# Moving the out_w multiply of the attention output from VectorE to GpSimd, with matching placement in the scatter and prologue schedules

A Trainium2 kernel in raw Bass, reviewed for correctness before it was run.

## The reference

~~~python
import numpy as np
import jax
import jax.numpy as jnp
def _softmax(x, axis=-1):
    return jax.nn.softmax(x, axis=axis)
def _gelu(x):
    return jax.nn.gelu(x, approximate=True)
def _silu(x):
    return jax.nn.silu(x)
def _sigmoid(x):
    return jax.nn.sigmoid(x)
def _layernorm(x, axis=-1, eps=1e-05):
    m = jnp.mean(x, axis=axis, keepdims=True)
    v = jnp.var(x, axis=axis, keepdims=True)
    return (x - m) / jnp.sqrt(v + eps)
def _scatter_add(tgt, idx, src, axis=0):
    return tgt.at[idx].add(src)
def _segment_sum(src, seg, n):
    return jax.ops.segment_sum(src, seg, n)
kernel_name = 'mk_xattn_ffn_d1_seqx_r4_112bde'
def setup_inputs(seed: int=0):
    np.random.seed(seed)
    _w = jnp.asarray
    def _rec_inputs():
        import jax
        import jax.numpy as jnp
        _rk = jax.random.key(seed)
        x = -0.0005207 + 1.001 * jax.random.normal(jax.random.fold_in(_rk, 1), (32, 128, 256), jnp.float32)
        _lenS = 128 - jax.random.randint(jax.random.fold_in(_rk, 7), (32,), 0, max(1, 128 // 4) + 1, jnp.int32)
        _lenS2 = 128 - jax.random.randint(jax.random.fold_in(_rk, 8), (32,), 0, max(1, 128 // 4) + 1, jnp.int32)
        _ctx_1024P = jax.random.normal(jax.random.fold_in(_rk, 11), (32, 16, 256), jnp.float32)
        _ctx_1024c = jax.random.dirichlet(jax.random.fold_in(_rk, 511), 0.3 * jnp.ones((16,), jnp.float32), (32, 128))
        _ctx_1024t = jnp.einsum('bsk,bkd->bsd', _ctx_1024c, _ctx_1024P)
        _ctx_1024t = _ctx_1024t * jax.lax.rsqrt(jnp.mean(jnp.square(_ctx_1024t)) + 1e-12) * 0.953939
        ctx_1024 = -0.000514642 + 1.00011 * (_ctx_1024t + 0.3 * jax.random.normal(jax.random.fold_in(_rk, 611), (32, 128, 256), jnp.float32))
        return (x, ctx_1024)
    x, ctx_1024 = _rec_inputs()
    def _L0_xattn_setup():
        import jax, jax.numpy as jnp
        import numpy as np
        B, S, E, NH = (1, 512, 256, 8)
        DH = E // NH
        EPS = 1e-06
        LN_EPS = 1e-05
        key = jax.random.key(seed)
        ks = jax.random.split(key, 8)
        q = jax.random.normal(ks[0], (B, S, E), dtype=jnp.float32)
        k = jax.random.normal(ks[1], (B, S, E), dtype=jnp.float32)
        v = jax.random.normal(ks[2], (B, S, E), dtype=jnp.float32)
        scale = 1.0 / np.sqrt(3 * E)
        igate_w = jax.random.normal(ks[3], (NH, 3 * E), dtype=jnp.float32) * scale
        igate_b = jax.random.normal(ks[4], (NH,), dtype=jnp.float32) * 0.1
        fgate_w = jax.random.normal(ks[5], (NH, 3 * E), dtype=jnp.float32) * scale
        fgate_b = jnp.linspace(3.0, 6.0, NH, dtype=jnp.float32)
        out_w = 1.0 + 0.1 * jax.random.normal(ks[6], (E,), dtype=jnp.float32)
        return {'q': q, 'k': k, 'v': v, 'igate_w': igate_w, 'igate_b': igate_b, 'fgate_w': fgate_w, 'fgate_b': fgate_b, 'out_w': out_w}
    _L0_xattn_all = _L0_xattn_setup()
    _L0_xattn_in = {k: v for k, v in _L0_xattn_all.items() if k in ('igate_w', 'igate_b', 'fgate_w', 'fgate_b', 'out_w')}
    del _L0_xattn_all
    def _L0_ffn_setup():
        import jax, jax.numpy as jnp
        import numpy as np
        TOP_K = 2
        key = jax.random.key(seed)
        ks = jax.random.split(key, 6)
        B, S, D, F, E = (2, 512, 256, 1024, 8)
        sd = 1.0 / np.sqrt(D)
        sf = 1.0 / np.sqrt(F)
        return {'x': jax.random.normal(ks[0], (B, S, D), jnp.float32), 'gate_w': jax.random.normal(ks[1], (D, E), jnp.float32) * sd, 'w1': jax.random.normal(ks[2], (E, D, F), jnp.float32) * sd, 'b1': jax.random.normal(ks[3], (E, F), jnp.float32) * 0.01, 'w2': jax.random.normal(ks[4], (E, F, D), jnp.float32) * sf, 'b2': jax.random.normal(ks[5], (E, D), jnp.float32) * 0.01}
    _L0_ffn_all = _L0_ffn_setup()
    _L0_ffn_in = {k: v for k, v in _L0_ffn_all.items() if k in ('gate_w', 'w1', 'b1', 'w2', 'b2')}
    del _L0_ffn_all
    return {'x': x, 'ctx_1024': ctx_1024, 'L0_xattn_igate_w': _L0_xattn_in['igate_w'], 'L0_xattn_igate_b': _L0_xattn_in['igate_b'], 'L0_xattn_fgate_w': _L0_xattn_in['fgate_w'], 'L0_xattn_fgate_b': _L0_xattn_in['fgate_b'], 'L0_xattn_out_w': _L0_xattn_in['out_w'], 'L0_ffn_gate_w': _L0_ffn_in['gate_w'], 'L0_ffn_w1': _L0_ffn_in['w1'], 'L0_ffn_b1': _L0_ffn_in['b1'], 'L0_ffn_w2': _L0_ffn_in['w2'], 'L0_ffn_b2': _L0_ffn_in['b2']}
def reference(x, ctx_1024, L0_xattn_igate_w, L0_xattn_igate_b, L0_xattn_fgate_w, L0_xattn_fgate_b, L0_xattn_out_w, L0_ffn_gate_w, L0_ffn_w1, L0_ffn_b1, L0_ffn_w2, L0_ffn_b2):
    import jax
    import jax.numpy as jnp
    def _L0_xattn_ref(q, k, v, igate_w, igate_b, fgate_w, fgate_b, out_w):
        import jax, jax.numpy as jnp
        import numpy as np
        B, S, E, NH = (1, 512, 256, 8)
        DH = E // NH
        EPS = 1e-06
        LN_EPS = 1e-05
        Bq, Sq, Eq = q.shape
        nh = igate_b.shape[0]
        dh = Eq // nh
        gi = jnp.concatenate([q, k, v], axis=-1)
        ig = (gi @ igate_w.T + igate_b).transpose(0, 2, 1)
        fg = (gi @ fgate_w.T + fgate_b).transpose(0, 2, 1)
        qh = q.reshape(Bq, Sq, nh, dh).transpose(0, 2, 1, 3)
        kh = k.reshape(Bq, Sq, nh, dh).transpose(0, 2, 1, 3)
        vh = v.reshape(Bq, Sq, nh, dh).transpose(0, 2, 1, 3)
        log_f = jax.nn.log_sigmoid(fg)
        cs = jnp.cumsum(log_f, axis=-1)
        diff = cs[..., :, None] - cs[..., None, :]
        mask = jnp.tril(jnp.ones((Sq, Sq), dtype=bool))
        log_fg_mat = jnp.where(mask, diff, -jnp.inf)
        log_D = log_fg_mat + ig[..., None, :]
        max_log_D = jnp.max(log_D, axis=-1, keepdims=True)
        D = jnp.exp(log_D - max_log_D)
        qk = jnp.einsum('bhsd,bhtd->bhst', qh, kh) / jnp.sqrt(jnp.float32(dh))
        C = qk * D
        normalizer = jnp.maximum(jnp.abs(C.sum(-1, keepdims=True)), jnp.exp(-max_log_D))
        h = jnp.einsum('bhst,bhtd->bhsd', C / (normalizer + EPS), vh)
        mean = h.mean(-1, keepdims=True)
        var = ((h - mean) ** 2).mean(-1, keepdims=True)
        hn = (h - mean) / jnp.sqrt(var + LN_EPS)
        hn = hn * out_w.reshape(nh, dh)[None, :, None, :]
        return hn.transpose(0, 2, 1, 3).reshape(Bq, Sq, Eq)
    def _L0_ffn_ref(x, gate_w, w1, b1, w2, b2):
        import jax, jax.numpy as jnp
        import numpy as np
        TOP_K = 2
        B, S, D = x.shape
        T = B * S
        xf = x.reshape(T, D)
        gate_scores = jax.nn.softmax(xf @ gate_w, axis=-1)
        topk_scores, topk_idx = jax.lax.top_k(gate_scores, TOP_K)
        topk_scores = topk_scores / jnp.sum(topk_scores, axis=-1, keepdims=True)
        h = jax.nn.gelu(jnp.einsum('td,edf->etf', xf, w1) + b1[:, None, :], approximate=False)
        y = jnp.einsum('etf,efd->etd', h, w2) + b2[:, None, :]
        tok = jnp.arange(T)
        y_sel = y[topk_idx.T, tok[None, :]]
        out = jnp.einsum('kt,ktd->td', topk_scores.T, y_sel)
        return out.reshape(B, S, D)
    x = x + _L0_xattn_ref(_layernorm(x, axis=-1), ctx_1024, ctx_1024, L0_xattn_igate_w, L0_xattn_igate_b, L0_xattn_fgate_w, L0_xattn_fgate_b, L0_xattn_out_w)
    x = x + _L0_ffn_ref(_layernorm(x, axis=-1), L0_ffn_gate_w, L0_ffn_w1, L0_ffn_b1, L0_ffn_w2, L0_ffn_b2)
    return x
_drawn_inputs = setup_inputs
def setup_inputs(seed=0):
    import zlib
    import numpy as np
    out = dict(_drawn_inputs(seed))
    spreads = {}
    factors = {'L0_xattn_igate_b': 64.0, 'L0_ffn_b1': 8.0, 'L0_ffn_b2': 8.0}
    for name, (base, spread) in spreads.items():
        noise = np.random.default_rng([zlib.crc32(name.encode()), seed]).standard_normal(out[name].shape)
        drawn = base * np.exp(spread * noise) if base else spread * noise
        out[name] = jnp.asarray(drawn.astype(out[name].dtype))
    for name, factor in factors.items():
        out[name] = (out[name] * factor).astype(out[name].dtype)
    return out
~~~

## The kernel before

This version passed the check below.

Parts that the change does not touch are left out, as marked.

~~~python
from contextlib import ExitStack
import concourse.bass as bass
from concourse import mybir
ALU = mybir.AluOpType
ACT = mybir.ActivationFunctionType
AX = mybir.AxisListType.X
F32 = mybir.dt.float32
F16 = mybir.dt.float16
BF16 = mybir.dt.bfloat16
I32 = mybir.dt.int32
P = 128
R = 2 * P
EPS = 1e-6
LN_EPS = 1e-5
BIG = 1e30
HUGE = 1e20
W_SCALE = 64.0
class Chain:
    def __init__(self, sem, per_step):
        self.sem, self.per_step, self.base, self.n = sem, per_step, 0, 0
    def begin(self, step, n=0):
        self.base, self.n = step * self.per_step, n
# ... lines 23 to 32 left out
def build(nc, x, ctx_in, igate_w, igate_b, fgate_w, fgate_b, out_w, gate_w, w1, b1, w2, b2, out):
    NB, S, D = x.shape
    NH = igate_b.shape[0]
    DH = D // NH
    HG = P // DH
    KC = D // P
    NE, _, F = w1.shape
    FC = F // P
    SB = 4
    NSTEP = NB // SB
    T = NB * S
    G = SB * NH
    QK_SCALE = float(DH) ** -0.5
    assert S == P and D == KC * P and NH == KC * HG and NSTEP % 2 == 0
    NT = (2 * T + NE * (R - 1)) // R
    NBIG = 2 * T // R
    NV = 2 * NE
    REGION = T + R
    PAD_ROW = NE * REGION
    TABLE = PAD_ROW + R
    ROW = D + P // 8
    F_TOK, F_REV, F_LESS, F_SECOND = D, D + 1, D + 2, D + 3
    LOOP_TURNS = (NBIG - 3) // 4
    EARLY = 13
    EARLY_STEPS = 5
    LATE = NT - EARLY
    LATE_BIG = NBIG - EARLY
    assert NT == NBIG + NE - 1 and R == 2 * P and NE % 2 == 0
    LOOP_FIRST = EARLY // 4
    assert EARLY_STEPS * SB * S * 2 // R - (NE - 1) >= EARLY and EARLY == 4 * LOOP_FIRST + 1
    HALVES = ((0, 0), (0, 1), (1, 0))
    DVE_NEXT, DVE_GATES, DVE_HERE, DVE_LAST, ACT_NEXT, ACT_HERE, ACT_LAST = 11, 2, 8, 8, 1, 1, 1
    DVE_CHOOSE, DVE_RECORDS = 9, 7
    DVE_SPLIT = 3
# ... lines 67 to 70 left out
    table = nc.dram_tensor("expert_rows", (TABLE, ROW), F32, kind="Internal").ap()
    w1_dram = w1.rearrange("e (k p) f -> (e k) p f", p=P)
    w2_dram = w2.rearrange("e (h c p) d -> (e h) p c d", h=2, p=P)
    NPIECE = NE * 4
    PW = 1024
    assert NPIECE == NB and F == PW and FC * D == 2 * PW
    with ExitStack() as ctx:
        def sb(name, shape, dt=F32):
            return ctx.enter_context(nc.sbuf_tensor(name, shape, dt))
        def sem(name):
            return ctx.enter_context(nc.semaphore(name))
# ... lines 82 to 90 left out
        E = sb("decay_slots", [P, SB, NH, P])
# ... lines 92 to 190 left out
        ps_s = ctx.enter_context(nc.psum_tensor("scores", [P, HG, 512], F32))
        ps_h = ctx.enter_context(nc.psum_tensor("pv", [P, 512], F32))
        ps_m = ctx.enter_context(nc.psum_tensor("gate_bank", [P, 512], F32))
        ps_x = ctx.enter_context(nc.psum_tensor("route_bank", [P, 512], F32))
        ps_t = ctx.enter_context(nc.psum_tensor("turn_bank", [P, 512], F32))
# ... lines 196 to 201 left out
        ps_tot = ps_x[:, 128:128 + NE]
        s_held = sem("held")
        s_const = sem("const_in")
        s_b2 = sem("b2_in")
# ... lines 206 to 241 left out
        s_xb = sem("xf_scale_ready")
        s_ho = sem("h_scaled")
        s_hw = sem("h_weighted")
        s_qn = sem("q_normed")
        s_vc = sem("v_ready")
# ... lines 247 to 288 left out
        SCATTERED = SB * 16
# ... lines 290 to 298 left out
        NEXT_LAST, LAST = divmod(NSTEP - 2, 2), divmod(NSTEP - 1, 2)
        SLOTS_FULL = [(EARLY_STEPS + 1 - n) // 2 for n in range(2)]
        SLOT = (R // P) * ROW
# ... lines 302 to 309 left out
        yo = [v_last[:, b * 2 * D:(b + 1) * 2 * D].rearrange("p (b d) -> p b d", d=D) for b in range(2)]
        yo += [work[:, 2 * b:2 * b + 2, :] for b in range(2)]
        low_homes = [xfn[:, :, :, :].rearrange("p a j w -> p (a j w)")[:, s * 1024:(s + 1) * 1024].bitcast(F16)
                     for s in range(2)]
# ... lines 314 to 316 left out
        NLOW = len(w1_low)
        ps_xt = ps_t
        ps_y = (ps_h, ps_m)
        FQ = FC // 4
# ... lines 321 to 337 left out
        class Turn:
            def __init__(self, i, u):
                self.i, self.u = i, u
                self.t = u if isinstance(i, int) and i == 0 else i * 4 + u
            def rows(self, ahead):
                return P if isinstance(self.t, int) and self.t + ahead >= NBIG else R
            def slot(self, ahead):
                return (self.u + ahead) % 4
# ... lines 346 to 353 left out
        with nc.Block() as block:
            @block.sync
            def _(sp):
                def consts():
                    sp.dma_start(gwr, gate_w.rearrange("(k p) e -> p k e", p=P)).then_inc(s_const, 16)
                    sp.dma_start(outw[:, :], out_w.partition_broadcast(P)).then_inc(s_const, 16)
                    for a, gate in ((0, igate_b), (1, fgate_b)):
                        sp.dma_start(graw[:, a, :], gate.partition_broadcast(P)).then_inc(s_const, 16)
                def weights(step, n):
                    g, half, q = number(step), n % 2, n // 2
                    if n >= 2 or some(step, 1):
                        sp.wait_ge(s_lo, g * 4 + (n - 1))
                        sp.sem_inc(s_held, 1)
                    dst = stage[:, half, :]
                    if half:
                        dst = dst.rearrange("p (c d) -> p c d", d=D)
                    sp.dma_start(dst, (w1_dram, w2_dram)[half][g * 2 + q]).then_inc(s_w[half], 16)
                def load_x(step):
                    g = number(step)
                    if some(step, 1):
                        sp.wait_ge(s_tq, g * SB)
                        sp.sem_inc(s_held, 1)
                    sp.dma_start(xin[:, :, :], xs_dram[g]).then_inc(s_x, 16)
                def load_ctx(step):
                    g = number(step)
                    if some(step, 1):
                        sp.wait_ge(s_tq, g * SB)
                        sp.sem_inc(s_held, 1)
                        sp.wait_ge(s_vm, g * 2)
                        sp.sem_inc(s_held, 1)
                    sp.dma_start(ctxb[:, :, :], ctx_dram[g]).then_inc(s_ctx, 16)
                def load_residual(step):
                    g = number(step)
                    if some(step, 1):
                        sp.wait_ge(s_xf, g * SB)
                        sp.sem_inc(s_held, 1)
                        sp.wait_ge(s_xo, g * 16)
                        sp.sem_inc(s_held, 1)
                    sp.dma_start(xres[:, :, :], xs_dram[g]).then_inc(s_xr, 16)
                def write_x1(step):
                    g = number(step)
                    sp.wait_ge(s_x1, g + 1)
                    sp.sem_inc(s_held, 1)
                    sp.dma_start(out_dram[g], xres[:, :, :]).then_inc(s_xo, 16)
                def body(last, step, nxt, after):
# ... lines 399 to 413 left out
                def clear(row):
                    sp.dma_start(table[row, :].rearrange("(b p) w -> p b w", p=P),
                                 zeros.unsqueeze(1).broadcast_to([P, R // P, ROW])).then_inc(s_clear, 16)
                def first_steps():
                    load_x(S0)
# ... lines 419 to 460 left out
                def turn(tr, first, left):
                    if left > 4:
                        sp.wait_ge(s_xT, tr.t + 1)
                        sp.wait_ge(s_id, tr.t + 1)
                        load(tr, 4)
                    m = tr.t - (4 * LOOP_TURNS + 1) if isinstance(tr.t, int) else -1
                    if 0 <= m < NT - NBIG:
                        copy_low(m)
# ... lines 469 to 477 left out
                load(Turn(0, 0), 3)
                load_residual(LAST)
                sp.wait_ge(s_s, (NSTEP - 1) * SB)
                sp.dma_start(b2r, b2.partition_broadcast(P)).then_inc(s_b2, 16)
                next_rows(0)
                next_rows(1)
                next_rows(2)
                write_x1(LAST)
                for n in range(3, EARLY - 4):
                    next_rows(n)
# ... lines 488 to 505 left out
            def _(pool):
                pool.sem_inc(s_af, FREE0)
                pool.memset(ident[:, :], 0.0).then_inc(s_c0, 1)
                pool.memset(tri[:, :], 1.0).then_inc(s_c0, 1)
# ... lines 510 to 518 left out
                pool.affine_select(out=tri_s[:, :], in_=tri_s[:, :], compare_op=ALU.is_ge, fill=0.0,
                                   base=-1, pattern=[[1, P]], channel_multiplier=-1).then_inc(s_cp, 1)
                pool.memset(ones[:, :], 1.0).then_inc(s_cp, 1)
                pool.memset(low[:, :], -3e38).then_inc(s_cp, 1)
                pool.affine_select(out=never[:, :], in_=never[:, :], compare_op=ALU.is_ge, fill=-BIG,
                                   base=0, pattern=[[1, P]], channel_multiplier=-1).then_inc(s_cp, 1)
                for to, one in ((ident_h, 1.0), (minus_h, -1.0)):
                    pool.affine_select(out=to[:, :], in_=to[:, :], compare_op=ALU.not_equal, fill=one,
                                       base=0, pattern=[[-1, P]], channel_multiplier=1).then_inc(s_cp, 1)
                for n, (to, one) in enumerate(((pick, 1.0), (unpick, -1.0))):
                    for r in range(3):
                        if r:
                            pool.wait_ge(s_pick[n], r)
                        pool.affine_select(out=to[:, :], in_=to[:, :], compare_op=ALU.not_equal, fill=one,
                                           base=-G * r, pattern=[[-1, G]],
                                           channel_multiplier=1).then_inc(s_pick[n], 1)
                heads = meanw[:, :].rearrange("p (k e) -> p k e", k=HG)
                pool.affine_select(out=heads, in_=heads, compare_op=ALU.is_ge, fill=0.0, base=0,
                                   pattern=[[-DH, HG], [0, DH]], channel_multiplier=1).then_inc(s_mean, 1)
                pool.wait_ge(s_mean, 1)
                pool.affine_select(out=heads, in_=heads, compare_op=ALU.is_ge, fill=0.0, base=DH - 1,
                                   pattern=[[DH, HG], [0, DH]], channel_multiplier=-1).then_inc(s_cp, 1)
                for p in range(2):
                    pool.memset(vaug[:, p, :, :, DH:DH + 1], 1.0).then_inc(s_cp, 1)
                pool.iota(it_rev[:, :, :], [[0, SB], [-1, NE]], base=NE, channel_multiplier=0).then_inc(s_cp, 1)
                pool.iota(it_base[:, :], [[REGION, NE]], base=0, channel_multiplier=0).then_inc(s_cp, 1)
                pool.iota(tile_i[:, :], [[1, LATE]], base=0, channel_multiplier=0).then_inc(s_cp, 1)
                pool.memset(split_i[:, 0:LATE_BIG - 1], 0.0).then_inc(s_cp, 1)
                pool.iota(split_i[:, LATE_BIG - 1:LATE], [[1, NE // 2], [0, 2]], base=0,
                          channel_multiplier=0).then_inc(s_cp, 1)
                pool.memset(second_i[:, 0:LATE_BIG + 1], 0.0).then_inc(s_cp, 1)
                pool.iota(second_i[:, LATE_BIG + 1:LATE], [[0, NE // 2 - 1], [-P, 2]], base=P,
                          channel_multiplier=0).then_inc(s_cp, 1)
                pool.iota(past_i[:, :], [[P, R // P]], base=1, channel_multiplier=1).then_inc(s_cp, 1)
                for p in range(2):
                    pool.memset(xfn[:, p, :, D:ROW], 0.0).then_inc(s_cp, 1)
                def scatter(step):
                    g = number(step)
                    if some(step, 2):
                        for done in s_sc[step[1]]:
                            pool.wait_ge(done, step[0] * SCATTERED)
                            pool.sem_inc(s_held, 1)
                    else:
                        pool.wait_ge(s_cp, 21)
                    pool.iota(xfn[:, step[1], :, F_TOK].bitcast(I32), [[S, SB]], base=g * SB * S,
                              channel_multiplier=1).then_inc(s_tok, 1)
                    pool.wait_ge(s_tok, g + 1)
                    pool.wait_ge(s_rec, g + 1)
                    pool.sem_inc(s_held, 1)
                    for j in range(SB):
                        for k in range(2):
                            if j:
                                pool.wait_ge(s_sc[step[1]][k], step[0] * SCATTERED + j * 16)
                                pool.sem_inc(s_held, 1)
                            pool.indirect_dma_start(
                                table, bass.IndirectOffsetOnAxis(ap=sloti[:, step[1], j, k:k + 1], axis=0),
                                xfn[:, step[1], j, :], None, bounds_check=TABLE - 1,
                                oob_is_err=False).then_inc(s_sc[step[1]][k], 16)
                def body(last, step, nxt, after):
                    if last is not None:
                        scatter(last)
                def first_steps():
                    scatter(S0)
                first_steps()
                run_steps(body, pool)
                def add_rows(tr):
                    k = tr.slot(-1)
                    for b in range(tr.rows(-1) // P):
                        pool.wait_ge(s_y, tr.t * 2 + (Y0 - 1 + b))
                        pool.sem_inc(s_held, 1)
                        pool.indirect_dma_start(out_rows, bass.IndirectOffsetOnAxis(ap=ids[:, k, b:b + 1], axis=0),
                                                yo[k][:, b, :], None, bounds_check=T - 1, oob_is_err=False,
                                                compute_op=ALU.add).then_inc(s_add, 16)
                    halves = max(tr.t - NBIG, 0) if isinstance(tr.t, int) else 0
                    pool.wait_ge(s_add, tr.t * (16 * 2) - 16 * halves)
                    pool.sem_inc(s_af, 1)
                def turn(tr, first, left):
                    add_rows(tr)
                pool.wait_ge(s_pv, (NSTEP - 1) * SB)
                pool.memset(zeros, 0.0).then_inc(s_zero, 1)
                pool.wait_ge(s_xo, 16 * EARLY_STEPS)
                for n in range(1, 3):
                    add_rows(Turn(0, n))
                scatter(NEXT_LAST)
                for n in range(3, 7):
                    add_rows(Turn(0, n))
                scatter(LAST)
                for n in range(7, EARLY):
                    add_rows(Turn(0, n))
                pool.wait_ge(s_xo, 16 * NSTEP)
                late_turns(pool, turn)
            @block.scalar
            def _(act):
                act.preload_act_table_set("natural_log_exp_and_others")
                for o, gate in ((0, igate_w), (NH, fgate_w)):
                    for r in range(HG):
                        act.dma_start(wraw[o + KC * r:o + KC * r + KC, :], gate[r::HG, :]).then_inc(s_const, 16)
                act.dma_start(b1raw, b1.rearrange("e (c p) -> (e c) p", p=P)).then_inc(s_const, 16)
                def rsqrt_guess(var, ln, y, chain, ready, done, count):
# ... lines 618 to 678 left out
                def weights_high(step, n):
                    g, half, q = number(step), n % 2, n // 2
                    act.wait_ge(s_w[half], (g * 2 + (q + 1)) * 16)
                    if half == 0:
                        dst = w1s[:, bass.ds(g, 1), 0, q, :].rearrange("p a f -> p (a f)")
                    else:
                        dst = w2s[:, bass.ds(g, 1), 0, q * (FC // 2):(q + 1) * (FC // 2), :].rearrange(
                            "p a c d -> p (a c d)")
                    act.activation(dst, stage[:, half, :], ACT.Copy, scale=W_SCALE).then_inc(s_hi, 1)
                def h_out(step, j):
# ... lines 689 to 693 left out
                    act.activation(Hs[:, j, :, :], h, ACT.Copy)
                    act.activation(work[:, j, :].rearrange("p (h e) -> p h e", h=NH), h[:, :, 0:DH],
                                   ACT.Square).then_inc(s_hev, 1)
                def h_guess(step):
# ... lines 698 to 946 left out
                def for_gelu():
                    act.preload_act_table_set("gelu_and_others")
                sixth, last = NEXT_LAST, LAST
                h_out(last, 1)
                decay(last, 3, 1)
# ... lines 952 to 997 left out
            def _(pe):
# ... lines 999 to 1371 left out
                def layer1(tr, expert, first, quarters=range(4)):
# ... lines 1373 to 1375 left out
                    for f in range(quarters[0] * FQ, (quarters[-1] + 1) * FQ):
# ... lines 1377 to 1380 left out
                        for a, parts in ((0, (0, 1)), (1, (0,))):
                            for k in range(KC):
                                if a and m >= 0:
                                    w = w1_low[m % NLOW][:, k, f * P:(f + 1) * P]
                                else:
                                    w = w1s[:, bass.ds(expert, 1), a, k, f * P:(f + 1) * P].rearrange("p a f -> p (a f)")
                                for b in parts:
# ... lines 1388 to 1406 left out
                def expert_of(t):
                    return pe.value_load(exi[0:1, bass.ds(t, 1)], min_val=0, max_val=NE - 1)
                def tile_turn(tr, first, left, beside=()):
                    beside = iter(tuple(beside) + (None,) * 8)
                    def routing():
                        op = next(beside)
                        if op is not None:
                            op[0](*op[1:])
                    nonlocal previous, expert, coming
                    held = isinstance(tr.t, int) and tr.t > 4 * LOOP_TURNS + 1
                    if held:
                        previous, expert = expert, coming
                    else:
                        if not first:
                            previous = expert_of(tr.t - 1)
# ... lines 1422 to 1437 left out
                previous = expert = coming = None
                pe.sem_inc(s_l2, L20)
                sixth, last = NEXT_LAST, LAST
                scores(last, 3)
                stream_before(last, 2, 3)
# ... lines 1443 to 1462 left out
            def _(dve):
# ... lines 1464 to 1468 left out
                def stats(c, src, parts, mean_var, var_eps, ready):
                    for j in range(SB):
                        c.inc(dve.bn_stats(parts[:, j, :], src[:, j, :]))
                    c.wait(dve)
                    dve.sem_inc(s_held, 1)
                    for j in range(SB):
                        c.inc(dve.bn_aggr(mean_var[:, j, :], parts[:, j, :]))
# ... lines 1476 to 1490 left out
                def gate_bias(step):
# ... lines 1492 to 1494 left out
                    dve.wait_ge(s_gt, g + 1)
                    bias = gbias[:, :, :].rearrange("p a h -> p (a h)").unsqueeze(1).broadcast_to([P, SB, 2 * NH])
                    c_dg.link(dve, dve.scalar_tensor_tensor(
                        out=gs[:, :, :, :].rearrange("p j a h -> p j (a h)"),
# ... lines 1499 to 1508 left out
                def next_a(step):
# ... lines 1510 to 1514 left out
                    c_dg.inc(dve.tensor_copy(csb[:, :], ps_cs))
                    gates_i = gs[:, :, 0, :].unsqueeze(1).broadcast_to([P, 3, SB, NH])
                    sums = ps_cs.rearrange("p (j h) -> p j h", j=SB).unsqueeze(1).broadcast_to([P, 3, SB, NH])
                    dve.tensor_tensor(acol[:, :, :].rearrange("p r (j h) -> p r j h", j=SB), gates_i, sums,
                                      ALU.subtract).then_inc(s_a, 1)
                def running_max(step):
# ... lines 1521 to 1525 left out
                    dve.tensor_copy(runs[:, 0, :], ps_aT).then_inc(s_ac, 1)
                    dve.tensor_tensor_scan(runs[:, 1, :], ps_aT, low[:, :].broadcast_to([3 * G, P]), -3e38, ALU.max,
                                           ALU.max).then_inc(s_run, 1)
                def split(step):
# ... lines 1530 to 1552 left out
                def weights_low(step, n):
# ... lines 1554 to 1556 left out
                    if half == 0:
                        hi, lo = (w1s[:, bass.ds(e, 1), a, k, :].rearrange("p a f -> p (a f)") for a in range(2))
                    else:
                        hi, lo = (w2s[:, bass.ds(e, 1), a, k * (FC // 2):(k + 1) * (FC // 2), :].rearrange("p a c d -> p (a c d)")
                                  for a in range(2))
# ... lines 1562 to 1570 left out
                def h_norm(step):
# ... lines 1572 to 1574 left out
                    dve.wait_ge(s_en, g + 1)
                    sq = work[:, :, :].rearrange("p j (h e) -> p (j h) e", h=NH)
                    c.inc(dve.tensor_reduce(ssq[:, :], sq, AX, ALU.add))
                    rows = Hs[:, :, :, DH]
# ... lines 1579 to 1589 left out
                def h_scaled(step):
                    g, c = number(step), c_dh
                    c.begin(g, 5)
                    sq = work[:, :, :].rearrange("p j (h e) -> p (j h) e", h=NH)
                    dve.wait_ge(s_hy, g + 1)
                    refine(c, hv[:, :], hy[:, :], ht[:, :])
                    h = Hs[:, :, :, :].rearrange("p j h e -> p (j h) e")[:, :, 0:DH]
                    dve.tensor_tensor(sq, h, hy[:, :].unsqueeze(2).broadcast_to([P, G, DH]), ALU.mult).then_inc(s_ho, 1)
                    c.end()
                def h_weighted(step):
                    dve.wait_ge(s_ho, number(step) + 1)
                    dve.tensor_tensor(work[:, :, :], work[:, :, :],
                                      outw[:, :].unsqueeze(1).broadcast_to([P, SB, D]), ALU.mult).then_inc(s_hw, 1)
                def x1_of(step):
                    g = number(step)
                    dve.wait_ge(s_hw, g + 1)
                    dve.wait_ge(s_xr, (g + 1) * 16)
                    dve.tensor_tensor(xres[:, :, :], xres[:, :, :], work[:, :, :], ALU.add).then_inc(s_x1, 1)
                def x1_stats(step):
                    g, c = number(step), c_dl
# ... lines 1610 to 1620 left out
                def wide(ap):
                    return ap.unsqueeze(2).broadcast_to([P, SB, NE])
                def choose(step):
                    g, c = number(step), c_cho
# ... lines 1625 to 1646 left out
                def records(step):
# ... lines 1648 to 1656 left out
                    c.link(dve, dve.tensor_tensor(rsum[:, :, :], ps_rank.rearrange("p (j e) -> p j e", j=SB),
                                                  fill[:, :].unsqueeze(1).broadcast_to([P, SB, NE]), ALU.add))
                    c.inc(dve.tensor_tensor(fill[:, :], fill[:, :], ps_tot, ALU.add))
                    for k in range(2):
# ... lines 1661 to 1665 left out
                def early_list():
# ... lines 1667 to 1676 left out
                    c.link(dve, dve.tensor_tensor_scan(end1[:, :], nt1f[:, :], zero1[:, :], 0.0, ALU.add, ALU.add))
                    jw, ew, nw = jf1[:, :].unsqueeze(2), end1[:, :].unsqueeze(1), nt1f[:, :].unsqueeze(1)
                    jw, ew, nw = (a.broadcast_to([P, EARLY, NE]) for a in (jw, ew, nw))
                    c.inc(dve.tensor_tensor(start1[:, :], end1[:, :], nt1f[:, :], ALU.subtract))
                    c.link(dve, dve.tensor_tensor(cmp1, jw, ew, ALU.is_ge))
# ... lines 1682 to 1696 left out
                def constants():
# ... lines 1698 to 1706 left out
                    c_cd.inc(dve.tensor_copy(fill[:, :], it_base[:, :]))
                    c_cd.wait(dve)
                    c_cd.link(dve, dve.tensor_tensor(wgr[:, KC:2 * KC, :], wgr[:, KC:2 * KC, :],
                                                     wgr[:, 2 * KC:3 * KC, :], ALU.add))
                    c_cd.link(dve, dve.tensor_scalar(wg[:, 0, :, :], wgr[:, 0:2 * KC, :], W_SCALE, None, ALU.mult))
                    c_cd.link(dve, dve.scalar_tensor_tensor(out=wg[:, 1, :, :], in0=wgr[:, 0:2 * KC, :], scalar=W_SCALE,
                                                            in1=wg[:, 0, :, :], op0=ALU.mult, op1=ALU.subtract))
                    c_cd.link(dve, dve.tensor_scalar(gw[:, 0, :, :], gwr, W_SCALE, None, ALU.mult))
                    c_cd.link(dve, dve.scalar_tensor_tensor(out=gw[:, 1, :, :], in0=gwr, scalar=W_SCALE,
                                                            in1=gw[:, 0, :, :], op0=ALU.mult, op1=ALU.subtract))
                    dve.sem_inc(s_cd, 1)
                def body(last, step, nxt, after):
                    if last is not None:
                        x1_norm(last)
                    if step is not None:
                        c_of(step, 2)
                    if after is not None:
                        next_stats(after)
                    if nxt is not None:
                        weights_low(nxt, 0)
                    if after is not None:
                        next_norm(after)
                    if step is not None:
                        c_of(step, 3)
                    if nxt is not None:
                        next_a(nxt)
                        weights_low(nxt, 1)
                        running_max(nxt)
                        split(nxt)
                        max_log_decay(nxt)
                    if step is not None:
                        h_norm(step)
                    if nxt is not None:
                        weights_low(nxt, 2)
                    if step is not None:
                        h_scaled(step)
                        h_weighted(step)
                    if last is not None:
                        choose(last)
                    if after is not None:
                        gate_bias(after)
                    if nxt is not None:
                        c_of(nxt, 0)
                    if after is not None:
                        log_f(after)
                    if step is not None:
                        x1_of(step)
                    if nxt is not None:
                        c_of(nxt, 1)
                        weights_low(nxt, 3)
                    if nxt is not None and after is None:
                        early_counts()
                        early_list()
                        c_of(nxt, 2)
                    if step is not None:
                        x1_stats(step)
                    if last is not None:
                        records(last)
                def first_steps():
                    next_stats(S0)
                    next_norm(S0)
                    weights_low(S0, 0)
                    constants()
                    weights_low(S0, 1)
                    gate_bias(S0)
                    next_stats(S1)
                    log_f(S0)
                    next_a(S0)
                    next_norm(S1)
                    running_max(S0)
                    split(S0)
                    weights_low(S0, 2)
                    max_log_decay(S0)
                    c_of(S0, 0)
                    next_stats(S2)
                    weights_low(S0, 3)
                    c_of(S0, 1)
                    gate_bias(S1)
                    weights_low(S1, 0)
                    next_norm(S2)
                    c_of(S0, 2)
                    log_f(S1)
                    next_a(S1)
                    c_of(S0, 3)
                    weights_low(S1, 1)
                    running_max(S1)
                    split(S1)
                    weights_low(S1, 2)
                    max_log_decay(S1)
                    h_norm(S0)
                    h_scaled(S0)
                    h_weighted(S0)
                    c_of(S1, 0)
                    x1_of(S0)
                    gate_bias(S2)
                    weights_low(S1, 3)
                    x1_stats(S0)
                    c_of(S1, 1)
                    x1_norm(S0)
                    weights_low(S2, 0)
                    log_f(S2)
                    next_stats(S3)
                    next_a(S2)
                    c_of(S1, 2)
                    next_norm(S3)
                    running_max(S2)
                    c_of(S1, 3)
                    split(S2)
                    weights_low(S2, 1)
                    weights_low(S2, 2)
                    h_norm(S1)
                    max_log_decay(S2)
                    h_scaled(S1)
                    h_weighted(S1)
                    x1_of(S1)
                    c_of(S2, 0)
                    choose(S0)
                    gate_bias(S3)
                    x1_stats(S1)
                    c_of(S2, 1)
                    weights_low(S2, 3)
                    log_f(S3)
                    records(S0)
                first_steps()
                run_steps(body, dve)
                def late_list0():
                    c = c_tl
                    big, small, late = slice(0, NE), slice(NE, NV), slice(EARLY, NT)
                    lim2 = lim[:, late]
                    dve.tensor_copy(ends[:, :], fill[:, :]).then_inc(s_end, 1)
                    c.inc(dve.tensor_copy(jf[:, :], tile_i[:, :]))
                    c.inc(dve.tensor_copy(splitf[:, :], split_i[:, :]))
                    c.inc(dve.tensor_copy(secondf[:, :], second_i[:, :]))
                    c.inc(dve.memset(zer, 0.0))
                    c.link(dve, dve.tensor_tensor(cntf[:, big], fill[:, :], base2[:, :], ALU.subtract))
                    c.link(dve, dve.tensor_scalar(cnti[:, big], cntf[:, big], float(P - 1), None, ALU.add))
                    c.inc(dve.tensor_scalar(toti[:, big], cnti[:, big], P.bit_length() - 1, None,
                                            ALU.logical_shift_right))
                    c.link(dve, dve.tensor_scalar(toti[:, small], cnti[:, big], R.bit_length() - 1, None,
                                                  ALU.logical_shift_right))
                    c.inc(dve.tensor_copy(ntf[:, big], toti[:, small]))
                    c.link(dve, dve.tensor_copy(totf[:, big], toti[:, big]))
                    c.inc(dve.scalar_tensor_tensor(out=ntf[:, small], in0=ntf[:, big], scalar=-2.0, in1=totf[:, big],
                                                   op0=ALU.mult, op1=ALU.add))
                def late_list1():
                    c = c_tl
                    big, small, late = slice(0, NE), slice(NE, NV), slice(EARLY, NT)
                    lim2 = lim[:, late]
                    c.inc(dve.tensor_copy(basef[:, big], base2[:, :]))
                    c.inc(dve.scalar_tensor_tensor(out=basef[:, small], in0=ntf[:, big], scalar=float(R),
                                                   in1=base2[:, :], op0=ALU.mult, op1=ALU.add))
                    for span in (big, small):
                        c.inc(dve.tensor_copy(stopf[:, span], fill[:, :]))
                    c.inc(dve.memset(stopf[:, NV:NV + 1], 0.0))
# ... lines 1861 to 1869 left out
                    c.link(dve, dve.tensor_tensor(jf[:, :], jf[:, :], lastf[:, :], ALU.subtract))
                    jw = jf[:, :].unsqueeze(2).broadcast_to([P, LATE, NV])
                    ew, nw = (a[:, 0:NV].unsqueeze(1).broadcast_to([P, LATE, NV]) for a in (endf, ntf))
                    c.link(dve, dve.tensor_tensor(cmpf[:, :, :], jw, ew, ALU.is_ge))
                    c.inc(dve.tensor_tensor(wide_t, cmpf[:, :, :], nw, ALU.mult))
                    c.link(dve, dve.tensor_reduce(exf[:, :], cmpf[:, :, :], AX, ALU.add))
                    c.link(dve, dve.tensor_reduce(pastf[:, :], wide_t, AX, ALU.add))
                def late_list2():
                    c = c_tl
                    big, small, late = slice(0, NE), slice(NE, NV), slice(EARLY, NT)
                    lim2 = lim[:, late]
                    sw, dw = (a[:, 0:NV].unsqueeze(1).broadcast_to([P, LATE, NV]) for a in (dstopf, deltaf))
                    c.link(dve, dve.tensor_tensor(wide_t, cmpf[:, :, :], sw, ALU.mult))
                    c.link(dve, dve.tensor_tensor(cmpf[:, :, :], cmpf[:, :, :], dw, ALU.mult))
# ... lines 1884 to 1927 left out
                def gate_rows(tr, expert):
# ... lines 1929 to 1939 left out
                    if tr.rows(-1) < R:
                        dve.sem_inc(s_yb, 1)
                        dve.wait_ge(s_y, tr.t * 2 + (Y0 - 1))
                        dve.sem_inc(s_y, 1)
                def turn(tr, first, left, beside=()):
                    if first:
                        row_fields(tr, 0)
                        split_rows(tr, 0)
                    else:
                        expert = dve.value_load(exi[0:1, bass.ds(tr.t - 1, 1)], min_val=0, max_val=NE - 1)
                    if left > 1:
# ... lines 1951 to 1953 left out
                        row_fields(tr, 1)
                    for routing in beside:
                        routing[0](*routing[1:])
                    if left > 0:
# ... lines 1958 to 1963 left out
                def start_of(t):
                    return dve.value_load(exi[0:1, bass.ds(t, 1)], min_val=0, max_val=NE - 1)
                dve.sem_inc(s_y, Y0)
                sixth, last = NEXT_LAST, LAST
                x1_norm(sixth)
                c_of(last, 3)
# ... lines 1970 to 1974 left out
                h_scaled(last)
                h_weighted(last)
                x1_of(last)
                for q in range(4):
                    split_gelu(Turn(0, 0), q)
# ... lines 1980 to 1998 left out
_INS = ["x", "ctx_1024", "L0_xattn_igate_w", "L0_xattn_igate_b", "L0_xattn_fgate_w", "L0_xattn_fgate_b",
        "L0_xattn_out_w", "L0_ffn_gate_w", "L0_ffn_w1", "L0_ffn_b1", "L0_ffn_w2", "L0_ffn_b2"]
def kernel(**inputs):
# ... lines 2002 to 2006 left out
    for name in _INS:
        a = np.ascontiguousarray(inputs[name])
        arrays[f"in_{name}"] = a
        args.append(nc.dram_tensor(f"in_{name}", a.shape, mybir.dt.from_np(a.dtype), kind="ExternalInput").ap())
    shape = arrays["in_x"].shape
    args.append(nc.dram_tensor("out_rows", shape, F32, kind="ExternalOutput").ap())
# ... lines 2013 to 2016 left out
~~~

## The change

The in-place multiply of `work` by the broadcast `outw` is taken off the busy VectorE queue and issued from GpSimd, which otherwise mostly waits between the expert-row scatters. In steady state the multiply for the step two ahead sits just before the last scatter DMA of a step. Steps 0 and 1 are done before the first scatter, and the last step stays on VectorE in the tail. `x1_of(S1)` is moved later so that VectorE has other work while GpSimd multiplies.

~~~diff
--- before.py
+++ after.py
@@ -551,9 +551,14 @@
                           channel_multiplier=0).then_inc(s_cp, 1)
                 pool.iota(past_i[:, :], [[P, R // P]], base=1, channel_multiplier=1).then_inc(s_cp, 1)
                 for p in range(2):
                     pool.memset(xfn[:, p, :, D:ROW], 0.0).then_inc(s_cp, 1)
-                def scatter(step):
+                def h_weighted(step):
+                    pool.wait_ge(s_ho, number(step) + 1)
+                    pool.sem_inc(s_held, 1)
+                    pool.tensor_tensor(work[:, :, :], work[:, :, :],
+                                       outw[:, :].unsqueeze(1).broadcast_to([P, SB, D]), ALU.mult).then_inc(s_hw, 1)
+                def scatter(step, beside=None):
                     g = number(step)
                     if some(step, 2):
                         for done in s_sc[step[1]]:
                             pool.wait_ge(done, step[0] * SCATTERED)
@@ -566,8 +571,10 @@
                     pool.wait_ge(s_rec, g + 1)
                     pool.sem_inc(s_held, 1)
                     for j in range(SB):
                         for k in range(2):
+                            if j == SB - 1 and k == 1 and beside is not None:
+                                h_weighted(beside)
                             if j:
                                 pool.wait_ge(s_sc[step[1]][k], step[0] * SCATTERED + j * 16)
                                 pool.sem_inc(s_held, 1)
                             pool.indirect_dma_start(
@@ -575,11 +582,13 @@
                                 xfn[:, step[1], j, :], None, bounds_check=TABLE - 1,
                                 oob_is_err=False).then_inc(s_sc[step[1]][k], 16)
                 def body(last, step, nxt, after):
                     if last is not None:
-                        scatter(last)
+                        scatter(last, None if nxt == LAST else nxt)
                 def first_steps():
-                    scatter(S0)
+                    h_weighted(S0)
+                    h_weighted(S1)
+                    scatter(S0, S2)
                 first_steps()
                 run_steps(body, pool)
                 def add_rows(tr):
                     k = tr.slot(-1)
@@ -1739,9 +1748,8 @@
                     if nxt is not None:
                         weights_low(nxt, 2)
                     if step is not None:
                         h_scaled(step)
-                        h_weighted(step)
                     if last is not None:
                         choose(last)
                     if after is not None:
                         gate_bias(after)
@@ -1794,9 +1802,8 @@
                     weights_low(S1, 2)
                     max_log_decay(S1)
                     h_norm(S0)
                     h_scaled(S0)
-                    h_weighted(S0)
                     c_of(S1, 0)
                     x1_of(S0)
                     gate_bias(S2)
                     weights_low(S1, 3)
@@ -1816,12 +1823,11 @@
                     weights_low(S2, 2)
                     h_norm(S1)
                     max_log_decay(S2)
                     h_scaled(S1)
-                    h_weighted(S1)
-                    x1_of(S1)
                     c_of(S2, 0)
                     choose(S0)
+                    x1_of(S1)
                     gate_bias(S3)
                     x1_stats(S1)
                     c_of(S2, 1)
                     weights_low(S2, 3)
~~~

## The check

The check is the build for the chip, then a run in the instruction-level simulator with its race detector on. The run must end, and the outputs must be finite and agree with the reference within bounds. The ways it can end:

A. it passes
B. a data race: two accesses to the same memory (SBUF, PSUM or DRAM) that nothing orders, a PSUM bank conflict among them
C. a semaphore race: a wait that different increments can meet, or an increment or clear that is not ordered with a wait and can change what the wait sees
D. deadlock or hang: instructions wait on each other for ever, whether the build finds the cycle, the simulator stops, or the run times out
E. NaN or inf turns up in an output or on the way
F. wrong values: finite, but they differ from the reference by more than the check allows
G. a read of memory that was never written or still holds another tile's data, or an access out of bounds
H. the build refuses the kernel: no space, an operand or instruction that the hardware rules do not allow, or a check of the builder such as low-precision accumulation
I. the chip stops the program with an error

## The review, before the run

**Coverage of steps.** NB=32 and SB=4 give NSTEP=8. The DVE prologue leaves S2 as the first `step` of `body`, so bodies run with step=2..6 and the tail handles step 7.
- GpSimd runs `h_weighted` for 0 and 1, then 2 inside `scatter(S0, S2)`.
- Bodies 2..5 call `scatter(n-1, n+1)` and cover 3, 4, 5 and 6.
- Body 6 has `nxt == LAST` and passes None.
- VectorE keeps `h_weighted(last)` for 7.

That makes eight increments of `s_hw`, one per step and in order, against waits `s_hw >= g+1`.

**Semaphores with two producers.** `s_hw` gets 7 increments from GpSimd and 1 from VectorE. `x1_of` of step 6 waits for 7 before VectorE can issue the eighth, so the producers are ordered. `s_ho` keeps its single producer, and h_scaled(n+1) cannot run before `x1_of(n)` has seen GpSimd's multiply.

**Deadlock, steady state.** In body n, VectorE runs `x1_norm(n-1)`, `h_scaled(n)`, `choose(n-1)`, `x1_of(n)`, `records(n-1)`.
- GpSimd needs `records(n-2)` to start `scatter(n-2)`, then `h_scaled(n)` before its last DMA.
- ScalarE's `x1_normed(n-1)` reuses the `xfn` half of step n-3. That scatter's last DMA follows the multiply of step n-1, which belongs to the previous body.
- `scatter(n-1)` needs `records(n-1)`, which follows `x1_of(n)`, already released by the multiply of n.

No cycle exists. The delayed token iota matters only if `x1_normed` waits on `s_tok`. It writes other columns of `xfn`, so no such wait is needed.

**Deadlock, prologue.** The GpSimd order is multiply S0, multiply S1, scatter S0. `h_scaled(S0)` and `h_scaled(S1)` both precede `records(S0)`, so this matches. `x1_of(S1)` now follows `c_of(S2, 0)` and `choose(S0)`. The body already places `x1_of(step)` after `choose(last)` and `c_of(nxt, 0)`. A hang from this move would need an engine such as ScalarE to wait for `s_x1 >= 2` before producing something `c_of(S2, 0)` or `choose(S0)` needs. ScalarE's queue is not fully shown.

**Races on `work`.**
- ScalarE's squares and the `h_norm` reduction come before `h_scaled`, whose completion raises `s_ho`. GpSimd waits on that and raises `s_hw`, and `x1_of` waits on `s_hw`.
- For steps 0 to 6 VectorE no longer waits on `s_ho` itself, but it learns of it through `s_hw` before `x1_of` and `h_norm` of the next step. Reuse of `Hs` and `hy` therefore stays ordered.
- The later alias `yo[2:4]` on `work` is written after `x1_of(LAST)`.
- The Trainium skill (GPSIMD Engine Reference) warns that consecutive Pool instructions are no barrier between its cores. The multiply stays on its own partitions, and the neighbouring scatter DMA reads `xfn`, not `work`.

**`outw`.** Its DMA must already have been awaited by the time the old VectorE multiply ran directly behind `h_scaled`. That ordering passes to GpSimd through `s_ho`.

**Legality and numerics.** All operands are fp32 SBUF tiles with equal shapes and a stride-0 broadcast; no PSUM is touched. The product is the same. The Trainium skill (GPSIMD Engine Reference) rates two-input elementwise work there about 2x slower, which is a timing cost only.

**Least trusted place.** This is `None if nxt == LAST else nxt`. Steps are tuples whose first item is probably a loop value, as `some(step, ...)` and `bass.ds(g, 1)` suggest. If `==` on such a value gave a truthy condition object, `(i, 1) == (3, 1)` would hold in every trip. The multiplies of S3 and S5 would vanish, and `x1_of(S3)` would wait for ever on `s_hw >= 4`. If its truth test raised, the build would stop. With ordinary inequality or an unrolled loop, only the final body drops the multiply, as the counts require. The shown code guards turn comparisons with `isinstance`, so this stays partly open. The remaining schedule is internally consistent.

Chances: A 68%, B 6%, C 3%, D 12%, E 1%, F 2%, G 1%, H 6%, I 1%.

Forecast: A.

## The result

The version passed the check. It also gave the right result on a Trainium2 chip.

## An earlier try

An earlier version of this change deadlocked:

~~~text
DeadlockException: Deadlock detected!
simulate(): machine quiescent with 46 timeline(s) still parked — deadlock:
  core 0 I-1109: parked on SemWait { wait: SyncWait { sync_type: semaphore, id: 186, ant_name: Some("records_ready"), wait_mode: sem_ge_imm, wait_value: Some(2), wait_reg: None }, receive_overhead_ns: 8 }
  core 0 I-158: parked on SemWait { wait: SyncWait { sync_type: semaphore, id: 124, ant_name: Some("weights_low"), wait_mode: sem_ge_imm, wait_value: Some(16), wait_reg: None }, receive_overhead_ns: 0 }
  core 0 I-18370: parked on SemWait { wait: SyncWait { sync_type: semaphore, id: 143, ant_name: Some("h_weighted"), wait_mode: sem_ge_imm, wait_value: Some(3), wait_reg: None }, receive_overhead_ns: 11 }
  core 0 I-2168: parked on SemWait { wait: SyncWait { sync_type: semaphore, id: 173, ant_name: Some("x1_ready"), wait_mode: sem_ge_imm, wait_value: Some(3), wait_reg: None }, receive_overhead_ns: 8 }
  core 0 I-2169: parked on DeviceAcquire { device: Engine { engine: Activation, component: WAIT_STAGE }, role: OTHER, parts: DeviceParts { mask: 65535, mode: 0 } }
[cut]
~~~

From that version to this one:

~~~diff
--- before.py
+++ after.py
@@ -565,35 +565,35 @@
                             pool.sem_inc(s_held, 1)
                     else:
                         pool.wait_ge(s_cp, 21)
                     pool.iota(xfn[:, step[1], :, F_TOK].bitcast(I32), [[S, SB]], base=g * SB * S,
                               channel_multiplier=1).then_inc(s_tok, 1)
                     pool.wait_ge(s_tok, g + 1)
                     pool.wait_ge(s_rec, g + 1)
                     pool.sem_inc(s_held, 1)
                     for j in range(SB):
-                        if j == SB - 1 and beside is not None:
-                            h_weighted(beside)
                         for k in range(2):
+                            if j == SB - 1 and k == 1 and beside is not None:
+                                h_weighted(beside)
                             if j:
                                 pool.wait_ge(s_sc[step[1]][k], step[0] * SCATTERED + j * 16)
                                 pool.sem_inc(s_held, 1)
                             pool.indirect_dma_start(
                                 table, bass.IndirectOffsetOnAxis(ap=sloti[:, step[1], j, k:k + 1], axis=0),
                                 xfn[:, step[1], j, :], None, bounds_check=TABLE - 1,
                                 oob_is_err=False).then_inc(s_sc[step[1]][k], 16)
                 def body(last, step, nxt, after):
                     if last is not None:
-                        scatter(last, step)
+                        scatter(last, None if nxt == LAST else nxt)
                 def first_steps():
                     h_weighted(S0)
                     h_weighted(S1)
-                    scatter(S0)
+                    scatter(S0, S2)
                 first_steps()
                 run_steps(body, pool)
                 def add_rows(tr):
                     k = tr.slot(-1)
                     for b in range(tr.rows(-1) // P):
                         pool.wait_ge(s_y, tr.t * 2 + (Y0 - 1 + b))
                         pool.sem_inc(s_held, 1)
                         pool.indirect_dma_start(out_rows, bass.IndirectOffsetOnAxis(ap=ids[:, k, b:b + 1], axis=0),
                                                 yo[k][:, b, :], None, bounds_check=T - 1, oob_is_err=False,
~~~

## Which parts matter

Each of these was run through the same check:

- the change without its part at lines 570 to 570 (from `if j:`) of the kernel before: deadlocked ("DeadlockException: Deadlock detected! / simulate(): machine quiescent with 46 timeline(s) still parked — deadlock: /   core 0 I-1109: parked on SemWait { wait: SyncWait { sync_type: semaphore, id: 186, ant_name: Some("records_ready"), wait_mode: sem_ge_imm, wait_value: Some(2), wait_reg: None }, receive_overhead_ns: 8 }")
- the change without its part at lines 579 to 581 (from `scatter(last)`) of the kernel before: deadlocked ("DeadlockException: Deadlock detected! / simulate(): machine quiescent with 9 timeline(s) still parked — deadlock: /   core 0 I-102: parked on SemWait { wait: SyncWait { sync_type: semaphore, id: 124, ant_name: Some("weights_low"), wait_mode: sem_ge_imm, wait_value: Some(8), wait_reg: None }, receive_overhead_ns: 0 }")

## Why

**Pairing of scatter and multiply.** This is the tightest place, and the earlier try decides it. VectorE's `body` runs, in code order, `h_scaled(step)`, `choose(last)`, `x1_of(step)` and, at the end, `records(last)`. GpSimd's `scatter(last, ...)` first reaches `pool.wait_ge(s_rec, g + 1)` and only later the multiply.

The prologue handles `h_scaled` for S0 and S1, so the first body has step 2 and last 1. The earlier try called `scatter(last, step)`.
- VectorE stands at `dve.wait_ge(s_hw, g + 1)` with value 3, ahead of `records(S1)`.
- GpSimd stands at the `s_rec` wait with value 2, ahead of the multiply of S2.
- VectorE waits for GpSimd's multiply, and GpSimd waits for VectorE's records.

The tool shows exactly these waits: "records_ready" at 2 and "h_weighted" at 3. The "weights_low" wait at 16 fits too. Counting one increment per call, VectorE has made 12 calls for S0 to S2 and 3 for S3 by then, and the sixteenth comes after `x1_of`.

The passing version shifts the multiply one scatter earlier: `scatter(S0, S2)`, then `scatter(last, None if nxt == LAST else nxt)`. The multiply of step n now sits in scatter(n-2). The `s_rec` wait of that scatter needs `records(n-2)`, which VectorE finishes in the body before, or in the prologue for S0.

**Not too early either.** Scatter(n-2) holds its last DMA until `h_scaled(n)`. VectorE reaches `h_scaled(n)` after ScalarE's `x1_normed(n-1)`, which uses the other `xfn` half, last scattered for step n-3. That scatter held only the multiply of n-1. By this count, pairing with a step one further ahead would close a cycle, because ScalarE's `x1_normed` would then need the half whose last DMA is held. That is not run, and the body of `x1_normed` is left out.

**Every step has one multiply.** VectorE lost the call in `body` and two calls in `first_steps`. GpSimd must supply steps 0 to 6, and VectorE's tail keeps step 7.
- Without the insertion at `if j:`, `s_hw` stops at 2 and `x1_of(S2)` waits for 3. GpSimd is then parked on records_ready 2, as the run shows.
- Without lines 579 to 581, GpSimd does no multiply and `x1_of(S0)` waits for 1. The parked weights_low wait at 8 fits: 7 such calls precede `x1_of(S0)`.

**The last step.** `None if nxt == LAST` keeps GpSimd away from step 7, which the tail multiplies by `h_weighted(last)`. Without this test `work` would get a second multiply and `s_hw` a ninth increment (not run). The opposite slip, dropping S3 or S5 as well, would leave `x1_of` waiting, so the pass rules it out.

**Data in `work`.** `h_scaled` raises `s_ho` on its write. GpSimd waits on `s_ho` and raises `s_hw` from the multiply itself, and `x1_of` waits on `s_hw`. Dropping either wait would leave two engines on `work` unordered (not run). The two producers of `s_hw` are ordered because `x1_of` for step 6 waits for 7 before VectorE's tail multiply.

**Not settled.** The earlier try and this version also differ in placing the multiply before k == 0 or before k == 1. By the code either position comes after the `s_rec` wait, so the pairing is what breaks the cycle, but the two were not run apart. Moving `x1_of(S1)` behind `choose(S0)` was not run separately either. The wait that keeps ScalarE from rewriting `work` lies in lines left out. The check reported no race there.

## On a chip

The simulator's pass is backed here by a right result on a Trainium2 chip, but nothing shown gives the time on the chip. The Trainium skill (SBUF — State Buffer) says a VectorE instruction with two SBUF inputs and a GpSimd instruction that reads SBUF contend for the shared port pair, and that the one starting second blocks until the first ends. How much the moved multiply delays VectorE or is delayed by it is therefore open.

## The review in hindsight

The forecast was right. The deciding step was the one under steady state: "GpSimd needs `records(n-2)` to start `scatter(n-2)`, then `h_scaled(n)` before its last DMA." Together with the check of the `xfn` half of step n-3, it places the multiply between two limits. The earlier try broke the first of these by pairing a scatter with the step one ahead instead of two.

The coverage count, seven multiplies on GpSimd and one on VectorE, was also sound. Both runs with a part left out deadlock in the way that count predicts.

The place named as least trusted, `None if nxt == LAST else nxt`, proved harmless. The review gave the correct test for it: if S3 were dropped, `x1_of(S3)` would wait for ever, so the pass closes that doubt. The pairing itself was the more fragile place. The review argued from the shown code that it was safe but did not say that a shift of one step would deadlock.

The prologue question about ScalarE and `s_x1 >= 2` was left open and is closed by the pass.

## What to carry to other kernels

When an instruction moves from one in-order queue to another, list every wait ahead of it in the new queue and ask whether the old queue satisfies that wait only after the point where it now needs the moved result. In a software pipeline, write this out with step numbers, because pairing with the wrong step deadlocked here while the pairing one step over passed. Count the increments on the hand-over semaphore over prologue, loop and tail. Leaving out either the inserted call or its call sites deadlocked the kernel, by the count at the first missing increment.
